# A change to a kernel

A Trainium2 kernel in raw Bass. Each change is traced through the code before it is run; then its result is given, and at the end why.

## The inputs

From the reference program:

~~~python
kernel_name = 'mk_adaln_ffn_d1_seqx_r8_1e8ca2'
~~~

The reference program's inputs, by name, type and shape:

~~~text
x: float32 [32, 32, 256]
itok_B_1_198: int32 [32]
L0_cond_weights: float32 [200, 32, 32]
L0_ffn_expert_bias: float32 [8]
L0_ffn_gate_w: float32 [8, 256]
L0_ffn_w1: float32 [8, 128, 256]
L0_ffn_w2: float32 [8, 256, 128]
L0_ffn_w3: float32 [8, 128, 256]
L0_ffn_sw1: float32 [128, 256]
L0_ffn_sw2: float32 [256, 128]
L0_ffn_sw3: float32 [128, 256]
~~~

## The kernel

This version passes the check below. Lines that stand in the diff are not repeated here, as marked.

~~~python
from contextlib import ExitStack
import concourse.bass as bass
# ... lines 3 to 8 stand in the diff
ACT = mybir.ActivationFunctionType
AX_X = mybir.AxisListType.X
P = 128
BATCH, CH, DIM = 32, 32, 256
KT = DIM // P
TOKENS = BATCH * CH
TILES = TOKENS // P
PER_TILE = P // CH
GROUPS = 2
GT = TOKENS // GROUPS
GTILES = TILES // GROUPS
EXPERTS = 8
# ... lines 21 to 28 stand in the diff
            return ctx.enter_context(nc.sbuf_tensor(name, shape, dt))
        def psum(name, shape):
            return ctx.enter_context(nc.psum_tensor(name, shape, F32))
        def sem(name):
            return ctx.enter_context(nc.semaphore(name))
        x_in = sb("x_in", [P, TILES, DIM])
        index_sb = sb("index_sb", [BATCH, 1], I32)
        cond_rows = sb("cond_rows", [BATCH, CH, CH])
# ... lines 37 to 44 stand in the diff
        xt_hi = sb("xt_hi", [P, KT, TOKENS], F32R)
        xt_lo = sb("xt_lo", [P, KT, TOKENS], F32R)
        w13_hi = [sb(f"w13_hi{i}", [P, W13], F32R) for i in range(2)]
        w13_lo = [sb(f"w13_lo{i}", [P, W13], F32R) for i in range(2)]
# ... lines 49 to 60 stand in the diff
        sa = [sb(f"sa{i}", [P, GT]) for i in range(2)]
        sbb = [sb(f"sb{i}", [P, GT]) for i in range(2)]
        silu = [sb(f"silu{i}", [P, GT]) for i in range(2)]
        hidden = [sb(f"hidden{i}", [P, GT]) for i in range(2)]
# ... lines 65 to 103 stand in the diff
        hidden_ready = sem("hidden_ready")
        hid_hi_ready = sem("hid_hi_ready")
        hid_lo_ready = sem("hid_lo_ready")
        summed = sem("summed")
        w13_hi_ready = sem("w13_hi_ready")
        w13_lo_ready = sem("w13_lo_ready")
        w2_hi_ready = sem("w2_hi_ready")
        w2_lo_ready = sem("w2_lo_ready")
# ... lines 112 to 137 stand in the diff
                    sp.dma_start(out[:, m, g * GT:(g + 1) * GT],
                                 result[:, m, g * GT:(g + 1) * GT]).then_inc(out_stored, 16)
            sp.wait_ge(out_stored, 16 * GROUPS * KT)
        @block.gpsimd
        def _(pool):
            pool.wait_ge(index_loaded, 16)
# ... lines 144 to 359 stand in the diff
                        if m == 0 and i == 2:
                            pe.wait_ge(hid_lo_ready, n + 1)
# ... lines 362 to 388 stand in the diff
    import concourse.bacc as bacc
    from concourse.bass_utils import run_bass_kernel_spmd
    x = np.asarray(x)
    x_tiles = x.reshape(TILES, P, DIM).transpose(1, 0, 2)
    residual = x.reshape(TOKENS, KT, P).transpose(2, 1, 0)
    def turned(w, sw):
        return np.concatenate([np.asarray(sw)[None], np.asarray(w)]).transpose(2, 0, 1)
    def halves(w):
        return w.reshape(KT, P, EXPERTS + 1, 1, HID).transpose(1, 2, 0, 3, 4)
    w13 = np.concatenate([halves(turned(L0_ffn_w1, L0_ffn_sw1)), halves(turned(L0_ffn_w3, L0_ffn_sw3))], axis=3)
    w2 = turned(L0_ffn_w2, L0_ffn_sw2)
    weights = np.concatenate([w13.reshape(P, EXPERTS + 1, W13), w2], axis=2)
    gate = np.asarray(L0_ffn_gate_w).T.reshape(KT, P, EXPERTS).transpose(1, 0, 2)
    arrays = {
        "x": x_tiles,
        "index": np.asarray(itok_B_1_198).reshape(BATCH, 1),
        "cond_w": np.asarray(L0_cond_weights).reshape(-1, CH * CH),
        "bias": np.asarray(L0_ffn_expert_bias),
        "gate": gate,
        "weights": weights,
        "residual": residual,
    }
    arrays = {name: np.ascontiguousarray(a) for name, a in arrays.items()}
    nc = bacc.Bacc("TRN2", target_bir_lowering=False, num_devices=1)
    args = [nc.dram_tensor(name, a.shape, mybir.dt.from_np(a.dtype), kind="ExternalInput").ap()
            for name, a in arrays.items()]
    scratch = nc.dram_tensor("scratch", (EXPERTS * TILES, P), F32, kind="Internal").ap()
    out = nc.dram_tensor("out", (P, KT, TOKENS), F32, kind="ExternalOutput").ap()
    adaln_ffn_kernel(nc, *args, scratch, out)
    got = run_bass_kernel_spmd(nc, [arrays], core_ids=[0]).results[0]["out"]
    return got.transpose(2, 1, 0).reshape(BATCH, CH, DIM)
~~~

## The check

Each version is built for the chip and then run in the instruction-level simulator with its race detector on. The run must end, and the outputs must be finite and agree with the reference within bounds. A version can fail by a data race, a semaphore race, a deadlock, NaN or inf, wrong values, a read of memory that it has not written, or a refusal by the build. The simulator fills memory that was never written with NaN and refuses most reads of bytes that still belong to an earlier tile.

## Change 1, to the kernel above

~~~diff
--- before.py
+++ after.py
@@ -3,6 +3,7 @@
 from concourse import mybir
 F32 = mybir.dt.float32
 F32R = mybir.dt.float32r
+BF16 = mybir.dt.bfloat16
 I32 = mybir.dt.int32
 U32 = mybir.dt.uint32
 ALU = mybir.AluOpType
@@ -21,8 +22,9 @@
 HID = 128
 W13 = KT * 2 * HID
 WCOLS = W13 + DIM
-STEPS = GROUPS * (EXPERTS + 1)
+PAIRS = EXPERTS // 2
 HBUFS = 4
+WARM_UP = 20
 def adaln_ffn_kernel(nc, x, index, cond_w, bias, gate, weights, residual, scratch, out):
     with ExitStack() as ctx:
         def sb(name, shape, dt=F32):
@@ -37,8 +39,9 @@
         cond_turned = sb("cond_turned", [CH, CH, BATCH])
         cond_diag = sb("cond_diag", [P, TILES, P])
         gate_in = sb("gate_in", [P, KT, EXPERTS])
-        gate_hi = sb("gate_hi", [P, KT, EXPERTS], F32R)
-        gate_lo = sb("gate_lo", [P, KT, EXPERTS], F32R)
+        gate_hi = sb("gate_hi", [P, KT, P], F32R)
+        gate_lo = sb("gate_lo", [P, KT, P], F32R)
+        logit_t = sb("logit_t", [EXPERTS, TOKENS])
         bias_sb = sb("bias_sb", [P, EXPERTS])
         w_in = sb("w_in", [P, EXPERTS + 1, WCOLS])
         residual_sb = sb("residual_sb", [P, KT, TOKENS])
@@ -49,12 +52,24 @@
         w2_hi = [sb(f"w2_hi{i}", [P, DIM], F32R) for i in range(2)]
         w2_lo = [sb(f"w2_lo{i}", [P, DIM], F32R) for i in range(2)]
         identity = sb("identity", [P, P])
-        earlier = sb("earlier", [P, EXPERTS, EXPERTS])
         score = sb("score", [P, TILES, EXPERTS])
         biased = sb("biased", [P, TILES, EXPERTS])
-        above = sb("above", [P, TILES, EXPERTS, EXPERTS])
-        tied = sb("tied", [P, TILES, EXPERTS, EXPERTS])
-        rank = sb("rank", [P, TILES, EXPERTS])
+        top = sb("top", [P, TILES, 8])
+        within = sb("within", [P, TILES, EXPERTS])
+        second = sb("second", [P, TILES, EXPERTS])
+        second_count = sb("second_count", [P, TILES, EXPERTS])
+        both = sb("both", [P, TILES])
+        served = sb("served", [P, TILES, EXPERTS])
+        eights = sb("eights", [P, 1])
+        falling_i = sb("falling_i", [1, EXPERTS], I32)
+        falling = sb("falling", [1, EXPERTS])
+        count8 = sb("count8", [1, EXPERTS])
+        key = sb("key", [1, EXPERTS])
+        key_sorted = sb("key_sorted", [1, EXPERTS])
+        used = sb("used", [1, EXPERTS])
+        unkeyed = sb("unkeyed", [1, EXPERTS])
+        order = sb("order", [1, 2 * EXPERTS], I32)
+        pairs = sb("pairs", [1, 1], I32)
         chosen = sb("chosen", [P, EXPERTS, TILES])
         chosen_t = sb("chosen_t", [EXPERTS * TILES, P])
         scale = sb("scale", [P, EXPERTS, TOKENS])
@@ -65,39 +80,48 @@
         hid_hi = [sb(f"hid_hi{i}", [P, GT], F32R) for i in range(HBUFS)]
         hid_lo = [sb(f"hid_lo{i}", [P, GT], F32R) for i in range(HBUFS)]
         result = sb("result", [P, KT, TOKENS])
-        warm = sb("warm", [P, 1])
+        warm = sb("warm", [P, GT], BF16)
         a_ps = [psum(f"a_ps{i}", [P, GT]) for i in range(2)]
         b_ps = [psum(f"b_ps{i}", [P, GT]) for i in range(2)]
         out_ps = [[psum(f"out_ps{m}{g}", [P, GT]) for g in range(GROUPS)] for m in range(KT)]
+        logit_ps = (a_ps[1], b_ps[1])
         score_ps = a_ps[1][:, 0:TILES * EXPERTS]
         chosen_ps = b_ps[1][0:EXPERTS * TILES, 0:P]
+        count_ps = a_ps[1][0:1, P:P + TILES * EXPERTS]
         index_loaded = sem("index_loaded")
         x_loaded = [sem(f"x_loaded{g}") for g in range(GROUPS)]
         gate_loaded = sem("gate_loaded")
         shared_loaded = sem("shared_loaded")
         routed_loaded = sem("routed_loaded")
         residual_loaded = sem("residual_loaded")
+        gather_started = sem("gather_started")
         cond_gathered = sem("cond_gathered")
+        warm_zeroed = sem("warm_zeroed")
         diag_zeroed = sem("diag_zeroed")
         cond_turned_ready = sem("cond_turned_ready")
         diag_ready = sem("diag_ready")
-        identity_blank = sem("identity_blank")
+        constants_blank = sem("constants_blank")
         constants_ready = sem("constants_ready")
         mixed_ready = sem("mixed_ready")
         xt_hi_ready = sem("xt_hi_ready")
         xt_lo_ready = sem("xt_lo_ready")
         gate_hi_ready = sem("gate_hi_ready")
         gate_lo_ready = sem("gate_lo_ready")
-        gate_done = sem("gate_done")
+        logit_done = sem("logit_done")
+        logit_t_ready = sem("logit_t_ready")
+        logit_turned = sem("logit_turned")
         score_ready = sem("score_ready")
         routing = sem("routing")
+        served_ready = sem("served_ready")
         chosen_ready = sem("chosen_ready")
         chosen_turned = sem("chosen_turned")
+        counted = sem("counted")
+        ordering = sem("ordering")
+        order_ready = sem("order_ready")
         chosen_t_ready = sem("chosen_t_ready")
         scale_written = sem("scale_written")
         scale_loaded = sem("scale_loaded")
         ab_ready = sem("ab_ready")
-        ab_used = sem("ab_used")
         sa_ready = sem("sa_ready")
         sb_ready = sem("sb_ready")
         silu_ready = sem("silu_ready")
@@ -112,26 +136,40 @@
         result_ready = sem("result_ready")
         out_stored = sem("out_stored")
         block = ctx.enter_context(nc.Block())
+        def pairs_to_run(engine):
+            engine.wait_ge(order_ready, 2)
+            return engine.value_load(pairs[0:1, 0:1], min_val=1, max_val=PAIRS)
+        def expert_of(engine, turn):
+            at = turn - 1
+            cell = order[0:1, at:at + 1] if isinstance(at, int) else order[0:1, bass.ds(at, 1)]
+            return engine.value_load(cell, min_val=0, max_val=EXPERTS - 1)
         @block.sync
         def _(sp):
             sp.dma_start(index_sb[:], index).then_inc(index_loaded, 16)
-            for g in range(GROUPS):
-                sp.dma_start(x_in[:, g * GTILES:(g + 1) * GTILES, :],
-                             x[:, g * GTILES:(g + 1) * GTILES, :]).then_inc(x_loaded[g], 16)
+            sp.dma_start(x_in[:, 0:GTILES, :], x[:, 0:GTILES, :]).then_inc(x_loaded[0], 16)
+            sp.wait_ge(gather_started, 1)
+            sp.dma_start(x_in[:, GTILES:TILES, :], x[:, GTILES:TILES, :]).then_inc(x_loaded[1], 16)
             sp.dma_start(gate_in[:], gate).then_inc(gate_loaded, 16)
             sp.dma_start(bias_sb[:], bias.partition_broadcast(P)).then_inc(gate_loaded, 16)
             sp.dma_start(w_in[:, 0, :], weights[:, 0, :]).then_inc(shared_loaded, 16)
-            half = EXPERTS // 2
-            for e in (1, 1 + half):
-                sp.dma_start(w_in[:, e:e + half, :], weights[:, e:e + half, :]).then_inc(routed_loaded, 16)
+            for e in (1, 1 + PAIRS):
+                sp.dma_start(w_in[:, e:e + PAIRS, :], weights[:, e:e + PAIRS, :]).then_inc(routed_loaded, 16)
+            sp.dma_start(residual_sb[:], residual).then_inc(residual_loaded, 16)
             sp.wait_ge(chosen_t_ready, 1)
             sp.dma_start(scratch, chosen_t[:]).then_inc(scale_written, 16)
+            rows = scratch.rearrange("(e t) c -> e (t c)", e=EXPERTS)
+            def load_scale(turn, cell):
+                e = expert_of(sp, turn)
+                sp.dma_start(scale[:, cell, :], rows[bass.ds(e, 1), :].to_broadcast([P, TOKENS])).then_inc(scale_loaded, 16)
+            running = pairs_to_run(sp)
             sp.wait_ge(scale_written, 16)
-            row = scratch.rearrange("r c -> (r c)")
-            for e in (0, half):
-                sp.dma_start(scale[:, e:e + half, :].rearrange("p e t -> p (e t)"),
-                             row[e * TOKENS:(e + half) * TOKENS].partition_broadcast(P)).then_inc(scale_loaded, 16)
-            sp.dma_start(residual_sb[:], residual).then_inc(residual_loaded, 16)
+            for turn in (1, 2):
+                load_scale(turn, turn - 1)
+            with sp.Fori(1, PAIRS) as i:
+                with sp.If(running > i):
+                    sp.wait_ge(scale_loaded, i * 32)
+                    for k in (1, 2):
+                        load_scale(i * 2 + k, bass.ds(i * 2 + (k - 1), 1))
             for g in range(GROUPS):
                 for m in range(KT):
                     sp.wait_ge(result_ready, g * KT + m + 1)
@@ -144,216 +182,263 @@
             pool.indirect_dma_start(
                 out=cond_rows[:].rearrange("b c d -> b (c d)"), out_offset=None,
                 in_=cond_w, in_offset=bass.IndirectOffsetOnAxis(ap=index_sb[:].bitcast(U32), axis=0),
+                engine_sem=gather_started,
             ).then_inc(cond_gathered, 16)
-            pool.memset(identity[:], 0.0).then_inc(identity_blank, 1)
-            pool.memset(earlier[:], 1.0).then_inc(identity_blank, 1)
-            pool.wait_ge(identity_blank, 2)
+            pool.memset(identity[:], 0.0).then_inc(constants_blank, 1)
+            pool.memset(within[:], 1.0).then_inc(constants_blank, 1)
+            pool.memset(eights[:], 8.0).then_inc(constants_ready, 1)
+            pool.memset(order[:], 0).then_inc(constants_ready, 1)
+            pool.iota(falling_i[:], pattern=[[-1, EXPERTS]], base=EXPERTS - 1,
+                      channel_multiplier=0).then_inc(constants_ready, 1)
+            pool.wait_ge(constants_blank, 2)
             pool.affine_select(out=identity[:], in_=identity[:], compare_op=ALU.not_equal, fill=1.0,
                                base=0, pattern=[[-1, P]], channel_multiplier=1).then_inc(constants_ready, 1)
-            pool.affine_select(out=earlier[:], in_=earlier[:], compare_op=ALU.is_gt, fill=0.0,
-                               base=0, pattern=[[1, EXPERTS], [-1, EXPERTS]],
-                               channel_multiplier=0).then_inc(constants_ready, 1)
-            def w13_low(e, slot, source):
-                pool.wait_ge(w13_hi_ready, e + 1)
+            pool.memset(within[:, :, 0:1], 0.0).then_inc(constants_ready, 1)
+            def w13_low(turn, slot, source):
+                pool.wait_ge(w13_hi_ready, turn + 1)
                 pool.tensor_tensor(w13_lo[slot][:], w_in[:, source, 0:W13], w13_hi[slot][:].bitcast(F32),
                                    ALU.subtract).then_inc(w13_lo_ready, 1)
-            def w2_low(e, slot, source):
-                pool.wait_ge(w2_hi_ready, e + 1)
+            def w2_low(turn, slot, source):
+                pool.wait_ge(w2_hi_ready, turn + 1)
                 pool.tensor_tensor(w2_lo[slot][:], w_in[:, source, W13:WCOLS], w2_hi[slot][:].bitcast(F32),
                                    ALU.subtract).then_inc(w2_lo_ready, 1)
+            def pair(turn):
+                first, then, next_ = (expert_of(pool, turn + k) for k in range(3))
+                w13_low(turn + 1, 0, bass.ds(then + 1, 1))
+                w2_low(turn, 1, bass.ds(first + 1, 1))
+                w13_low(turn + 2, 1, bass.ds(next_ + 1, 1))
+                w2_low(turn + 1, 0, bass.ds(then + 1, 1))
             w13_low(0, 0, 0)
-            w13_low(1, 1, 1)
             w2_low(0, 0, 0)
-            with pool.Fori(0, EXPERTS // 2 - 1) as i:
-                for k in (1, 2):
-                    e = i * 2 + k
-                    w13_low(e + 1, (k + 1) % 2, bass.ds(e + 1, 1))
-                    w2_low(e, k % 2, bass.ds(e, 1))
-            w13_low(EXPERTS, 0, EXPERTS)
-            w2_low(EXPERTS - 1, 1, EXPERTS - 1)
-            w2_low(EXPERTS, 0, EXPERTS)
+            running = pairs_to_run(pool)
+            w13_low(1, 1, bass.ds(expert_of(pool, 1) + 1, 1))
+            pair(1)
+            with pool.Fori(1, PAIRS) as i:
+                with pool.If(running > i):
+                    pair(i * 2 + 1)
         @block.scalar
         def _(act):
-            def w13_high(e, slot, source, reuse=True):
-                if reuse:
-                    act.wait_ge(ab_ready, (e - 2) * 4 + 4)
+            def w13_high(slot, source):
                 act.copy(w13_hi[slot][:], w_in[:, source, 0:W13]).then_inc(w13_hi_ready, 1)
-            def w2_high(e, slot, source, reuse=True):
-                if reuse:
-                    act.wait_ge(summed, (e - 2) * 4 + 4)
+            def w2_high(slot, source):
                 act.copy(w2_hi[slot][:], w_in[:, source, W13:WCOLS]).then_inc(w2_hi_ready, 1)
-            def silu_step(n, k, reuse=True):
+            def silu_step(n, k):
                 act.wait_ge(sa_ready, n - 1)
                 act.wait_ge(hidden_ready, n - 1)
                 act.activation(silu[k % 2][:], sa[k % 2][:], ACT.Silu).then_inc(silu_ready, 1)
-            def high_step(n, k, reuse=True):
+            def high_step(n, k):
                 act.wait_ge(hidden_ready, n + 1)
-                if reuse:
-                    act.wait_ge(summed, (n - HBUFS) * 2 + 2)
                 act.copy(hid_hi[k % HBUFS][:], hidden[k % 2][:]).then_inc(hid_hi_ready, 1)
             act.wait_ge(gate_loaded, 32)
-            act.copy(gate_hi[:], gate_in[:]).then_inc(gate_hi_ready, 1)
+            act.wait_ge(gate_hi_ready, 1)
+            act.copy(gate_hi[:, :, 0:EXPERTS], gate_in[:]).then_inc(gate_hi_ready, 1)
             act.wait_ge(shared_loaded, 16)
-            w13_high(0, 0, 0, reuse=False)
+            w13_high(0, 0)
+            w2_high(0, 0)
             for g in range(GROUPS):
                 act.wait_ge(mixed_ready, g + 1)
                 for m in range(KT):
                     act.copy(xt_hi[:, m, g * GT:(g + 1) * GT], out_ps[m][g][:]).then_inc(xt_hi_ready, 1)
-            act.wait_ge(gate_done, 1)
+            for g in range(GROUPS):
+                act.wait_ge(logit_done, g + 1)
+                act.copy(logit_t[:, g * GT:(g + 1) * GT], logit_ps[g][0:EXPERTS, :]).then_inc(logit_t_ready, 1)
+            act.wait_ge(logit_turned, 1)
             act.activation(score[:].rearrange("p t e -> p (t e)"), score_ps, ACT.Sigmoid).then_inc(score_ready, 1)
-            for n in range(GROUPS):
-                act.wait_ge(ab_ready, 2 * n + 1)
-                act.activation(silu[n][:], a_ps[n][:], ACT.Silu).then_inc(silu_ready, 1)
-                if n == 0:
-                    act.wait_ge(routed_loaded, 32)
-                    w13_high(1, 1, 1, reuse=False)
-                else:
-                    w2_high(0, 0, 0, reuse=False)
-                high_step(n, n, reuse=False)
+            act.wait_ge(ab_ready, 1)
+            act.activation(silu[0][:], a_ps[0][:], ACT.Silu).then_inc(silu_ready, 1)
             act.wait_ge(chosen_turned, 1)
             act.copy(chosen_t[:], chosen_ps).then_inc(chosen_t_ready, 1)
-            def expert(e, k, source13, source2, last=False):
-                n = e * 2
-                silu_step(n, 2 * k)
-                if not last:
-                    w13_high(e + 1, (k + 1) % 2, source13)
-                high_step(n, 2 * k)
-                silu_step(n + 1, 2 * k + 1)
-                w2_high(e, k % 2, source2)
-                high_step(n + 1, 2 * k + 1)
-            silu_step(2, 2)
-            w13_high(2, 0, 2)
-            high_step(2, 2, reuse=False)
-            silu_step(3, 3)
-            w2_high(1, 1, 1, reuse=False)
-            high_step(3, 3, reuse=False)
-            with act.Fori(0, EXPERTS // 2 - 1) as i:
-                for k in (2, 3):
-                    e = i * 2 + k
-                    expert(e, k, bass.ds(e + 1, 1), bass.ds(e, 1))
-            expert(EXPERTS, EXPERTS, None, EXPERTS, last=True)
+            high_step(0, 0)
+            running = pairs_to_run(act)
+            act.wait_ge(routed_loaded, 32)
+            w13_high(1, bass.ds(expert_of(act, 1) + 1, 1))
+            act.wait_ge(ab_ready, 3)
+            act.activation(silu[1][:], a_ps[1][:], ACT.Silu).then_inc(silu_ready, 1)
+            high_step(1, 1)
+            def pair(turn):
+                first, then, next_ = (expert_of(act, turn + k) for k in range(3))
+                n = turn * 2
+                silu_step(n, 2)
+                w13_high(0, bass.ds(then + 1, 1))
+                high_step(n, 2)
+                silu_step(n + 1, 3)
+                w2_high(1, bass.ds(first + 1, 1))
+                high_step(n + 1, 3)
+                silu_step(n + 2, 4)
+                w13_high(1, bass.ds(next_ + 1, 1))
+                high_step(n + 2, 4)
+                silu_step(n + 3, 5)
+                w2_high(0, bass.ds(then + 1, 1))
+                high_step(n + 3, 5)
+            pair(1)
+            with act.Fori(1, PAIRS) as i:
+                with act.If(running > i):
+                    pair(i * 2 + 1)
         @block.vector
         def _(dve):
+            dve.memset(warm[:], 0.0).then_inc(warm_zeroed, 1)
             dve.memset(cond_diag[:], 0.0).then_inc(diag_zeroed, 1)
+            dve.memset(gate_hi[:].bitcast(F32), 0.0).then_inc(gate_hi_ready, 1)
+            dve.memset(gate_lo[:].bitcast(F32), 0.0).then_inc(gate_lo_ready, 1)
             dve.wait_ge(cond_gathered, 16)
             dve.transpose(cond_turned[:], cond_rows[:].rearrange("b c d -> b d c")).then_inc(cond_turned_ready, 1)
             dve.wait_ge(cond_turned_ready, 1)
             dve.wait_ge(diag_zeroed, 1)
-            for j in range(PER_TILE):
-                dve.tensor_copy(cond_diag[j * CH:(j + 1) * CH, :, j * CH:(j + 1) * CH],
-                                cond_turned[:].rearrange("c d (i j) -> c i d j", j=PER_TILE)[:, :, :, j]
-                                ).then_inc(diag_ready, 1)
-            dve.wait_ge(gate_hi_ready, 1)
-            dve.tensor_tensor(gate_lo[:], gate_in[:], gate_hi[:].bitcast(F32), ALU.subtract).then_inc(gate_lo_ready, 1)
+            turned = cond_turned[:].rearrange("c d (i j) -> c i d j", j=PER_TILE)
+            for g in range(GROUPS):
+                tiles = slice(g * GTILES, (g + 1) * GTILES)
+                for j in range(PER_TILE):
+                    dve.tensor_copy(cond_diag[j * CH:(j + 1) * CH, tiles, j * CH:(j + 1) * CH],
+                                    turned[:, tiles, :, j]).then_inc(diag_ready, 1)
+            dve.wait_ge(gate_hi_ready, 2)
+            dve.wait_ge(gate_lo_ready, 1)
+            dve.tensor_tensor(gate_lo[:, :, 0:EXPERTS], gate_in[:], gate_hi[:, :, 0:EXPERTS].bitcast(F32),
+                              ALU.subtract).then_inc(gate_lo_ready, 1)
+            dve.wait_ge(constants_ready, 5)
+            dve.tensor_copy(falling[:], falling_i[:]).then_inc(ordering, 1)
             for g in range(GROUPS):
                 for m in range(KT):
                     dve.wait_ge(xt_hi_ready, g * KT + m + 1)
                     dve.tensor_tensor(xt_lo[:, m, g * GT:(g + 1) * GT], out_ps[m][g][:],
                                       xt_hi[:, m, g * GT:(g + 1) * GT].bitcast(F32),
                                       ALU.subtract).then_inc(xt_lo_ready, 1)
+            steps = [0]
+            def then(instruction, done=None):
+                steps[0] += 1
+                instruction.then_inc(routing, 1)
+                dve.wait_ge(routing, steps[0])
+            grid = [P, TILES, EXPERTS]
+            highest, runner = top[:, :, 0:1], top[:, :, 1:2]
+            dve.wait_ge(score_ready, 1)
+            then(dve.tensor_tensor(biased[:], score[:],
+                                   bias_sb[:].rearrange("p (o e) -> p o e", o=1).to_broadcast(grid), ALU.add))
+            for t in range(TILES):
+                last = dve.max(top[:, t, :], biased[:, t, :])
+            then(last)
+            dve.tensor_tensor(second[:], biased[:], runner.to_broadcast(grid), ALU.is_equal).then_inc(routing, 1)
+            dve.tensor_tensor(both[:].rearrange("p (t o) -> p t o", o=1), highest, runner,
+                              ALU.is_equal).then_inc(routing, 1)
+            dve.tensor_tensor(served[:], biased[:], runner.to_broadcast(grid), ALU.is_gt).then_inc(routing, 1)
+            steps[0] += 3
+            dve.wait_ge(routing, steps[0])
+            then(dve.tensor_tensor_scan(second_count[:].rearrange("p t e -> p (t e)"),
+                                        within[:].rearrange("p t e -> p (t e)"),
+                                        second[:].rearrange("p t e -> p (t e)"), 0.0, ALU.mult, ALU.add))
+            then(dve.scalar_tensor_tensor(out=second_count[:], in0=second_count[:], scalar=-1.0,
+                                          in1=both[:].rearrange("p (t o) -> p t o", o=1).to_broadcast(grid),
+                                          op0=ALU.add, op1=ALU.is_le))
+            then(dve.tensor_tensor(second[:], second[:], second_count[:], ALU.mult))
+            dve.tensor_tensor(served[:], served[:], second[:], ALU.add).then_inc(served_ready, 1)
+            dve.wait_ge(served_ready, 1)
+            dve.tensor_tensor(chosen[:].rearrange("p e t -> p t e"), served[:], score[:],
+                              ALU.mult).then_inc(chosen_ready, 1)
+            def shared(n):
+                dve.wait_ge(ab_ready, 2 * n + 2)
+                dve.wait_ge(silu_ready, n + 1)
+                dve.tensor_tensor(hidden[n][:], silu[n][:], b_ps[n][:], ALU.mult).then_inc(hidden_ready, 1)
             def low_step(n, k):
                 dve.wait_ge(hid_hi_ready, n + 1)
                 dve.tensor_tensor(hid_lo[k % HBUFS][:], hidden[k % 2][:], hid_hi[k % HBUFS][:].bitcast(F32),
                                   ALU.subtract).then_inc(hid_lo_ready, 1)
-            dve.wait_ge(score_ready, 1)
-            dve.tensor_tensor(biased[:], score[:],
-                              bias_sb[:].rearrange("p (o e) -> p o e", o=1).to_broadcast([P, TILES, EXPERTS]),
-                              ALU.add).then_inc(routing, 1)
-            dve.wait_ge(routing, 1)
-            other = biased[:].rearrange("p t (o e) -> p t o e", o=1).to_broadcast([P, TILES, EXPERTS, EXPERTS])
-            own = biased[:].rearrange("p t (e o) -> p t e o", o=1).to_broadcast([P, TILES, EXPERTS, EXPERTS])
-            dve.tensor_tensor(above[:], other, own, ALU.is_gt).then_inc(routing, 1)
-            dve.tensor_tensor(tied[:], other, own, ALU.is_equal).then_inc(routing, 1)
-            dve.wait_ge(constants_ready, 2)
-            dve.wait_ge(routing, 3)
-            dve.tensor_tensor(tied[:], tied[:],
-                              earlier[:].rearrange("p (o e) f -> p o e f", o=1)
-                              .to_broadcast([P, TILES, EXPERTS, EXPERTS]), ALU.mult).then_inc(routing, 1)
-            dve.wait_ge(routing, 4)
-            dve.tensor_tensor(above[:], above[:], tied[:], ALU.add).then_inc(routing, 1)
-            dve.wait_ge(routing, 5)
-            dve.tensor_reduce(rank[:], above[:], AX_X, ALU.add).then_inc(routing, 1)
-            dve.wait_ge(routing, 6)
-            dve.scalar_tensor_tensor(out=chosen[:].rearrange("p e t -> p t e"), in0=rank[:], scalar=2.0,
-                                     in1=score[:], op0=ALU.is_lt, op1=ALU.mult).then_inc(chosen_ready, 1)
-            for n in range(GROUPS):
-                dve.wait_ge(ab_ready, 2 * n + 2)
-                dve.wait_ge(silu_ready, n + 1)
-                dve.tensor_tensor(hidden[n][:], silu[n][:], b_ps[n][:], ALU.mult).then_inc(hidden_ready, 1)
-                low_step(n, n)
-            def step(n, k, e, first=False):
-                g = k % 2
-                span = scale[:, e, g * GT:(g + 1) * GT]
-                if len(span.shape) == 3:
-                    span = span.rearrange("p o t -> p (o t)")
+            dve.wait_ge(counted, 1)
+            dve.tensor_reduce(count8[:], count_ps.rearrange("o (t e) -> o e t", e=EXPERTS), AX_X,
+                              ALU.add).then_inc(ordering, 1)
+            dve.wait_ge(ordering, 2)
+            dve.scalar_tensor_tensor(out=key[:], in0=count8[:], scalar=8.0, in1=falling[:],
+                                     op0=ALU.min, op1=ALU.add).then_inc(ordering, 1)
+            dve.wait_ge(ordering, 3)
+            dve.max(key_sorted[:], key[:]).then_inc(ordering, 1)
+            dve.wait_ge(ordering, 4)
+            dve.tensor_scalar(used[:], key_sorted[:], 7.5, None, ALU.is_gt).then_inc(ordering, 1)
+            dve.tensor_scalar(unkeyed[:], key_sorted[:], -1.0, 7.0, ALU.mult, ALU.add).then_inc(ordering, 1)
+            dve.wait_ge(ordering, 6)
+            dve.scalar_tensor_tensor(out=order[:, 0:EXPERTS], in0=used[:], scalar=8.0, in1=unkeyed[:],
+                                     op0=ALU.mult, op1=ALU.add).then_inc(order_ready, 1)
+            dve.tensor_reduce(count8[:, 0:1], used[:].rearrange("o (i k) -> o k i", k=2)[:, 0, :], AX_X,
+                              ALU.add).then_inc(ordering, 1)
+            dve.wait_ge(ordering, 7)
+            dve.tensor_copy(pairs[:], count8[:, 0:1]).then_inc(order_ready, 1)
+            shared(0)
+            low_step(0, 0)
+            shared(1)
+            running = pairs_to_run(dve)
+            def step(n, k, span, first=False):
                 dve.wait_ge(ab_ready, n * 2 + 1)
                 dve.wait_ge(silu_ready, n - 1)
                 dve.tensor_tensor(sa[k % 2][:], a_ps[k % 2][:], span, ALU.mult).then_inc(sa_ready, 1)
                 dve.wait_ge(ab_ready, n * 2 + 2)
                 dve.tensor_tensor(sbb[k % 2][:], b_ps[k % 2][:], span, ALU.mult).then_inc(sb_ready, 1)
-                if not first:
-                    low_step(n - 1, k - 1)
+                low_step(n - 1, k - 1)
                 dve.wait_ge(silu_ready, n + 1)
                 dve.wait_ge(sb_ready, n - 1)
                 dve.wait_ge(hid_hi_ready, n - 1)
                 dve.tensor_tensor(hidden[k % 2][:], silu[k % 2][:], sbb[k % 2][:],
                                   ALU.mult).then_inc(hidden_ready, 1)
             dve.wait_ge(scale_loaded, 32)
-            step(2, 2, 0, first=True)
-            step(3, 3, 0)
-            with dve.Fori(0, EXPERTS // 2 - 1) as i:
-                for k in range(4, 8):
-                    step(i * 4 + k, k, bass.ds(i * 2 + (k // 2 - 1), 1))
-            for n in (STEPS - 2, STEPS - 1):
-                step(n, n, EXPERTS - 1)
-            low_step(STEPS - 1, STEPS - 1)
+            for n in range(2, 6):
+                step(n, n, scale[:, n // 2 - 1, n % 2 * GT:(n % 2 + 1) * GT])
+            with dve.Fori(1, PAIRS) as i:
+                with dve.If(running > i):
+                    dve.wait_ge(scale_loaded, i * 32 + 32)
+                    for k in range(2, 6):
+                        span = scale[:, bass.ds(i * 2 + (k // 2 - 1), 1), k % 2 * GT:(k % 2 + 1) * GT]
+                        step(i * 4 + k, k, span.rearrange("p o t -> p (o t)"))
+            n = running * 4
+            low_step(n + 1, 1)
             dve.wait_ge(residual_loaded, 16)
             for g in range(GROUPS):
                 for m in range(KT):
-                    dve.wait_ge(summed, 2 * (STEPS - 2 + g) + m + 1)
+                    dve.wait_ge(summed, n * 2 + (2 * g + m + 1))
                     dve.tensor_tensor(result[:, m, g * GT:(g + 1) * GT], out_ps[m][g][:],
                                       residual_sb[:, m, g * GT:(g + 1) * GT], ALU.add).then_inc(result_ready, 1)
         @block.tensor
         def _(pe):
-            pe.wait_ge(diag_ready, PER_TILE)
+            pe.wait_ge(warm_zeroed, 1)
+            for _ in range(WARM_UP):
+                pe.matmul(a_ps[0][:], warm[:, 0:P], warm[:], start=True, stop=True)
             for g in range(GROUPS):
                 pe.wait_ge(x_loaded[g], 16)
+                pe.wait_ge(diag_ready, PER_TILE * (g + 1))
                 for t in range(g * GTILES, (g + 1) * GTILES):
                     for m in range(KT):
                         col = (t - g * GTILES) * P
                         last = pe.matmul(out_ps[m][g][:, col:col + P], x_in[:, t, m * P:(m + 1) * P],
                                          cond_diag[:, t, :], start=True, stop=True)
                 last.then_inc(mixed_ready, 1)
-            pe.wait_ge(gate_lo_ready, 1)
+            pe.wait_ge(gate_hi_ready, 2)
+            pe.wait_ge(gate_lo_ready, 2)
             for g in range(GROUPS):
                 pe.wait_ge(xt_hi_ready, KT * (g + 1))
                 pe.wait_ge(xt_lo_ready, KT * (g + 1))
-                for t in range(g * GTILES, (g + 1) * GTILES):
-                    passes = [(xv, gv, m) for m in range(KT)
-                              for xv, gv in ((xt_hi, gate_hi), (xt_hi, gate_lo), (xt_lo, gate_hi))]
-                    for i, (xv, gv, m) in enumerate(passes):
-                        last = pe.matmul(score_ps[:, t * EXPERTS:(t + 1) * EXPERTS], xv[:, m, t * P:(t + 1) * P],
-                                         gv[:, m, :], start=(i == 0), stop=(i == len(passes) - 1))
-            last.then_inc(gate_done, 1)
-            def up_step(n, k, e, slot):
+                passes = [(gv, xv, m) for gv, xv in ((gate_hi, xt_hi), (gate_lo, xt_hi), (gate_hi, xt_lo))
+                          for m in range(KT)]
+                for i, (gv, xv, m) in enumerate(passes):
+                    last = pe.matmul(logit_ps[g][:], gv[:, m, :], xv[:, m, g * GT:(g + 1) * GT],
+                                     start=(i == 0), stop=(i == len(passes) - 1))
+                last.then_inc(logit_done, 1)
+            pe.wait_ge(constants_ready, 5)
+            pe.wait_ge(logit_t_ready, GROUPS)
+            for t in range(TILES):
+                last = pe.transpose(score_ps[:, t * EXPERTS:(t + 1) * EXPERTS], logit_t[:, t * P:(t + 1) * P],
+                                    identity[0:EXPERTS, 0:EXPERTS])
+            last.then_inc(logit_turned, 1)
+            def up_step(turn, k, slot):
                 g = k % 2
-                if k >= 2:
-                    pe.wait_ge(hidden_ready if k < 4 else sb_ready, n - 1 if k < 4 else n - 3)
                 if g == 0:
-                    pe.wait_ge(w13_hi_ready, e + 1)
-                    pe.wait_ge(w13_lo_ready, e + 1)
+                    pe.wait_ge(w13_hi_ready, turn + 1)
+                    pe.wait_ge(w13_lo_ready, turn + 1)
                 for which, bank in enumerate((a_ps[k % 2], b_ps[k % 2])):
                     for m in range(KT):
                         col = (m * 2 + which) * HID
-                        for i, (wv, xv) in enumerate(((w13_hi[slot], xt_hi), (w13_hi[slot], xt_lo), (w13_lo[slot], xt_hi))):
-                            last = pe.matmul(bank[:], wv[:, col:col + HID], xv[:, m, g * GT:(g + 1) * GT],
+                        for i, (wv, xv) in enumerate(((w13_hi, xt_hi), (w13_hi, xt_lo), (w13_lo, xt_hi))):
+                            last = pe.matmul(bank[:], wv[slot][:, col:col + HID], xv[:, m, g * GT:(g + 1) * GT],
                                              start=(m == 0 and i == 0), stop=(m == KT - 1 and i == 2))
                     last.then_inc(ab_ready, 1)
-            def down_step(n, k, e, slot, first=False, final=False):
+            def down_step(turn, n, k, slot, first=False, final=False):
                 g = k % 2
                 if g == 0:
-                    pe.wait_ge(w2_hi_ready, e + 1)
-                    pe.wait_ge(w2_lo_ready, e + 1)
+                    pe.wait_ge(w2_hi_ready, turn + 1)
+                    pe.wait_ge(w2_lo_ready, turn + 1)
                 pe.wait_ge(hid_hi_ready, n + 1)
                 for m in range(KT):
                     for i, (wv, hv) in enumerate(((w2_hi, hid_hi), (w2_lo, hid_hi), (w2_hi, hid_lo))):
@@ -362,27 +447,35 @@
                         last = pe.matmul(out_ps[m][g][:], wv[slot][:, m * P:(m + 1) * P], hv[k % HBUFS][:],
                                          start=first and i == 0, stop=final and i == 2, skip_group_check=True)
                     last.then_inc(summed, 1)
-            up_step(0, 0, 0, 0)
-            pe.wait_ge(score_ready, 1)
-            up_step(1, 1, 0, 0)
-            pe.wait_ge(hidden_ready, 2)
+            up_step(0, 0, 0)
+            pe.wait_ge(served_ready, 1)
+            pe.matmul(count_ps, eights[:], served[:].rearrange("p t e -> p (t e)"), start=True,
+                      stop=True).then_inc(counted, 1)
             pe.wait_ge(chosen_ready, 1)
-            pe.wait_ge(constants_ready, 2)
             pe.transpose(chosen_ps, chosen[:].rearrange("p e t -> p (e t)"), identity[:]).then_inc(chosen_turned, 1)
-            up_step(2, 2, 1, 1)
-            down_step(0, 0, 0, 0, first=True)
             pe.wait_ge(chosen_t_ready, 1)
-            up_step(3, 3, 1, 1)
-            down_step(1, 1, 0, 0, first=True)
-            with pe.Fori(0, EXPERTS // 2 - 1) as i:
-                for k in range(4, 8):
-                    up_step(i * 4 + k, k, i * 2 + k // 2, (k // 2) % 2)
-                    down_step(i * 4 + (k - 2), k - 2, i * 2 + (k // 2 - 1), (k // 2 - 1) % 2)
-            for n in (STEPS - 2, STEPS - 1):
-                up_step(n, n, EXPERTS, 0)
-                down_step(n - 2, n - 2, EXPERTS - 1, 1)
-            for n in (STEPS - 2, STEPS - 1):
-                down_step(n, n, EXPERTS, 0, final=True)
+            pe.wait_ge(ordering, 2)
+            up_step(0, 1, 0)
+            for k in (0, 1):
+                down_step(0, k, k, 0, first=True)
+            running = pairs_to_run(pe)
+            for n in (2, 3):
+                up_step(1, n, 1)
+            for n in (4, 5):
+                pe.wait_ge(sb_ready, n - 3)
+                up_step(2, n, 0)
+                down_step(1, n - 2, n - 2, 1)
+            with pe.Fori(1, PAIRS) as i:
+                with pe.If(running > i):
+                    turn = i * 2 + 1
+                    for k in range(2, 6):
+                        n = i * 4 + k
+                        pe.wait_ge(sb_ready, n - 3)
+                        up_step(turn + (k // 2 - 1), k, k // 2 % 2)
+                        down_step(turn + (k // 2 - 2), n - 2, k - 2, (k // 2 - 1) % 2)
+            n = running * 4
+            for g in range(GROUPS):
+                down_step(running * 2, n + g, g, 0, final=True)
 def kernel(x, itok_B_1_198, L0_cond_weights, L0_ffn_expert_bias, L0_ffn_gate_w, L0_ffn_w1, L0_ffn_w2, L0_ffn_w3,
            L0_ffn_sw1, L0_ffn_sw2, L0_ffn_sw3):
     import numpy as np
~~~

### Trace

1. Hunks in order.
 - Constants: `BF16`, `PAIRS` (4) and `WARM_UP` are added; `STEPS` goes.
 - Buffers: `gate_hi`/`gate_lo` grow to [P, KT, P]. `logit_t`, the top-two buffers, `order` and `pairs` are added. `earlier`, `above`, `tied` and `rank` go.
 - `warm` becomes bf16 [P, GT]. `logit_ps` and `count_ps` alias `a_ps[1]`/`b_ps[1]`.
 - Semaphores: `gather_started`, `warm_zeroed`, `logit_*`, `served_ready`, `counted`, `ordering` and `order_ready` are added; `ab_used` goes.
 - Sync: loads are reordered, and scale rows are fetched per turn through `order`.
 - GpSimd: constants are rebuilt, and weight low halves follow `order`.
 - Scalar: the reuse waits on `ab_ready` and `summed` go, `logit_t` copies come in, and pairs run under `If`.
 - Vector: new routing, then the order computation, `shared`, and a `step` that always calls `low_step(n - 1, k - 1)`.
 - Tensor: warm-up, transposed logits, the count matmul, and a new order of up and down steps.

2. Are the constants complete before use? GpSimd increments `constants_ready` for `eights`, `order`, the iota, `identity` and the second `within` memset, five in all. Vector and Tensor both do `wait_ge(constants_ready, 5)`, the final value. The `identity` select and the column memset of `within` come after `pool.wait_ge(constants_blank, 2)`. Closed.

3. Who writes the 120 new columns of the gate buffers? Vector memsets both buffers whole. Scalar waits `gate_hi_ready >= 1` before overwriting columns 0 to 7, and at that point only the memset can have met the wait. Vector waits for 2, and for `gate_lo_ready` 1, before the subtraction. Tensor waits for 2 on each. Memory is ordered. The memset goes through a float32 view of an F32R buffer; the Trainium skill does not say whether a builder objects, so a small doubt stays.

4. Does the routing pick two experts? `top[:, :, 1:2]` is the second-highest value. `served` takes the scores above it. The scan resets where `within` is 0 and counts equals inclusively. `(count - 1) <= both` admits one equal, or two when the top two tie. Each dependent operation waits on `routing`; for the eight `max` instructions only the last increments, and that queue is strict FIFO by the Trainium skill's PSUM page. The values are right.

5. Does the order decode? `key` is min(8·count, 8) + 7 − e. A used expert has 15 − e, giving 8 + 7 − (15 − e) = e; an unused one has 7 − e, giving e. `pairs` counts used cells at positions 0, 2, 4 and 6, which is at least 1. A padding expert has zero scale. For the last pair `next_` reads `order` cell 8, which the 16-cell memset covers. The indices are sound.

6. Do the shared banks collide? Logit group 0 goes to `a_ps[1]` and group 1 to `b_ps[1]`. The score transposes wait for `logit_t_ready` 2. The count matmul waits for `served_ready`, hence follows Scalar's read of `score_ps`. `up_step(0, 1, 0)` rewrites both banks after `chosen_t_ready` 1 and `ordering` 2, so both reads are done. No conflict here.

7. Are the dropped reuse waits implied? `high_step(n)` waits `hidden_ready >= n + 1`, which needs up step n finished; Tensor issues down step n − 4 earlier, and the Trainium skill's TensorE page says matmuls start and complete in program order. `w13_high(0, ...)` follows `silu_step(n)`, whose `sa_ready >= n - 1` means the a half of up step n is complete, so both steps of the earlier turn in that slot are over. `w2_high(1, ...)` follows up step n + 1, which sits behind down step n − 3. The reuse is covered.

8. Now the start-up by hand. Scalar: score, `ab_ready` 1, `silu[0]`, `chosen_turned`, `chosen_t`, `high_step(0, 0)`, `order_ready` 2, `w13_high(1)`, `ab_ready` 3, `silu[1]`, `high_step(1, 1)`. Vector: `chosen`, `counted`, the order, `shared(0)`, `low_step(0, 0)`, `shared(1)`, `scale_loaded` 32, then step 2. Tensor: `up_step(0, 0, 0)`, count, transpose, `up_step(0, 1, 0)`, then `down_step(0, 0, 0, 0)` and `down_step(0, 1, 1, 0)`, then `up_step(1, 2, 1)`.
 Up to `up_step(0, 1, 0)` each wait is met: `ab_ready` reaches 4, `hidden_ready` 2, `hid_hi_ready` 2.

9. Can the two down steps finish? In each, at m = 0 and i = 2, Tensor does `pe.wait_ge(hid_lo_ready, n + 1)`. For n = 0 it needs 1, which `low_step(0, 0)` gives after `hid_hi_ready` 1. For n = 1 it needs 2. Only `low_step` increments `hid_lo_ready`, and after `shared(1)` Vector has no `low_step(1, 1)`. The call for step 1 sits inside `step(2, 2, ...)`, as `low_step(n - 1, k - 1)`.

10. What stands before that call? `dve.wait_ge(ab_ready, n * 2 + 1)` with n = 2 needs 5, and then `dve.wait_ge(ab_ready, n * 2 + 2)` needs 6. Steps 0 and 1 of Tensor give only 4. Values 5 and 6 come from `for n in (2, 3): up_step(1, n, 1)`, issued after `for k in (0, 1): down_step(0, k, k, 0, first=True)`. Tensor therefore waits for Vector's second low half, while Vector waits for Tensor's third up step. The replaced code issued `up_step(2, 2, 1, 1)` before `down_step(0, ...)` and `up_step(3, 3, 1, 1)` before `down_step(1, ...)`, so there the cycle did not exist.

11. Could another path break the cycle? Scalar after `high_step(1, 1)` enters `pair(1)` and waits `sa_ready >= 1`, which step 2 on Vector supplies. GpSimd waits for `w13_hi_ready` 3, which is behind that Scalar wait. Sync's scale loads only satisfy `scale_loaded`. No engine other than Vector touches `hid_lo_ready`. The cycle holds on every schedule and for any data.

12. Remaining places. Sync waits `scale_loaded >= i * 32` before each new pair of loads, so its counts are unambiguous. The final `summed` value n·2 + 2g + m + 1 with n = 4·running matches two increments per down step. These are never reached.

13. Weighing: the cycle of steps 9 and 10 is certain, while the F32R memset view of step 3 is only a doubt about the build. No data or semaphore race was found in the part that runs first. The forecast is a deadlock with Tensor stuck at `hid_lo_ready` 2 and Vector at `ab_ready` 5.

Verdict before the run: it deadlocks (chance of passing: 3 in 100).

### Result

The version deadlocked.

~~~text
DeadlockException: Deadlock detected!
simulate(): machine quiescent with 13 timeline(s) still parked — deadlock:
  Core 0: DVE waits for PE, PE waits for DVE.
  The program has branches, so an instruction said to be still to come may never run.
  Core 0: DVE is stuck at I-750 (EventSemaphore, just before kernel.py:368): ab_ready (Sem134) is 4 and must be >= 5. PE I-1082 (Matmult, kernel.py:434) would add 1, but comes 13 instructions after I-1061, where PE is stuck; 15 more instructions would add to it.
  Core 0: PE is stuck at I-1061 (Matmult, kernel.py:447): hid_lo_ready (Sem140) is 1 and must be >= 2. DVE I-755 (TensorTensor, kernel.py:341) would add 1, but comes 3 instructions after I-750, where DVE is stuck; 8 more instructions would add to it.
  Core 0: ACT is stuck at I-481 (EventSemaphore, just before kernel.py:228): sa_ready (Sem135) is 0 and must be >= 1. DVE I-751 (TensorTensor, kernel.py:368) would add 1, but comes 1 instruction after I-750, where DVE is stuck; 7 more instructions would add to it.
  Core 0: SP is stuck at I-170 (DMACopy, kernel.py:176): result_ready (Sem146) is 0 and must be >= 1. DVE I-931 (TensorTensor, kernel.py:392) would add 1, but comes 75 instructions afte
~~~

## Trying a fix

Steps 9 and 10 of the trace found this fault. In the message, PE at `I-1061` has `hid_lo_ready` 1 and needs 2, while DVE at `I-750` has `ab_ready` 4 and needs 5. The repair issues `up_step(1, 2, 1)` before `down_step(0, 1, 1, 0, first=True)`, leaving Vector's new order intact.

~~~diff
--- before.py
+++ after.py
@@ -457,9 +457,9 @@
             pe.wait_ge(ordering, 2)
             up_step(0, 1, 0)
-            for k in (0, 1):
-                down_step(0, k, k, 0, first=True)
+            down_step(0, 0, 0, 0, first=True)
             running = pairs_to_run(pe)
-            for n in (2, 3):
-                up_step(1, n, 1)
+            up_step(1, 2, 1)
+            down_step(0, 1, 1, 0, first=True)
+            up_step(1, 3, 1)
             for n in (4, 5):
                 pe.wait_ge(sb_ready, n - 3)
~~~

Up step 2 brings `ab_ready` to 6, so Vector reaches `low_step(1, 1)` and raises `hid_lo_ready` to 2. Its banks are free, since down step 0 waited for `hid_hi_ready` 1; up step 3 likewise follows the wait for 2. Counts and slots stay unchanged. The remaining risk is a fault in the branches, loops or final steps that the deadlock hid; recounting their waits shows none, so passing is likely. Chance of passing: 88 in 100.

The patched version passed the check.

The run confirms that giving Tensor up step 2 ahead of down step 1 cures the fault; a chip was not tried. No wait is added and Vector's new order stays. Given up is the change's order of both first down steps before routed work: down step 1 now also stands behind turn 1's `w13` waits. Vector is another place: `low_step(1, 1)` after `shared(1)`, skipped in step 2.

## Why change 1 failed

The deciding rule is that a wait holds its engine's later instructions; the code and the message show it. In the passing kernel two things protected these lines: `low_step(n, n)` ran directly after each of the first two `hidden` products, with `first=True` skipping it in step 2, and Tensor issued up steps 2 and 3 early enough. A chip would hang too (not run): the Trainium skill's page on debugging hangs lists unsatisfiable semaphore waits as a cause.

The trace in hindsight. The trace's forecast was right; steps 9 and 10 decided it, with the reported values.

Step 4, "Each dependent operation waits on `routing`": the `chosen` product waits on `served_ready`.

Step 11, "No engine other than Vector touches `hid_lo_ready`": Tensor waits on it; only Vector increments it.

Step 12, "These are never reached": this holds for the `summed` waits, but SP is parked on `result_ready`, so it is already past its loop with the `scale_loaded` waits.

Step 3's doubt about the memset through a float32 view is settled for this builder: the patched version keeps those lines and passes. Step 13 carries only that doubt, and the pass shows no second fault.

To carry over. When a change moves a producer into a later pipelined step or reorders the consumer's engine, list the waits ahead of the producer and check that none needs, directly or through other engines, work queued behind the consumer's wait.
